# Reworked drain of the attention pipeline for the last batch: PE order, PSUM banks for the last exponents, and the final output projection and residual add

A Trainium2 kernel in raw Bass, reviewed for correctness before it was run.

## The reference

~~~python
import numpy as np
import jax
import jax.numpy as jnp
def _softmax(x, axis=-1):
    return jax.nn.softmax(x, axis=axis)
def _gelu(x):
    return jax.nn.gelu(x, approximate=True)
def _silu(x):
    return jax.nn.silu(x)
def _sigmoid(x):
    return jax.nn.sigmoid(x)
def _layernorm(x, axis=-1, eps=1e-05):
    m = jnp.mean(x, axis=axis, keepdims=True)
    v = jnp.var(x, axis=axis, keepdims=True)
    return (x - m) / jnp.sqrt(v + eps)
def _scatter_add(tgt, idx, src, axis=0):
    return tgt.at[idx].add(src)
def _segment_sum(src, seg, n):
    return jax.ops.segment_sum(src, seg, n)
kernel_name = 'mk_prb_d1_jaxref_r8_66ae17'
def setup_inputs(seed: int=0):
    np.random.seed(seed)
    _w = jnp.asarray
    def _L0_attn_setup():
        import jax, jax.numpy as jnp
        import numpy as np
        HIDDEN = 256
        HEADS = 16
        HEAD_DIM = HIDDEN // HEADS
        NEG = -10000000000.0
        key = jax.random.key(seed)
        k1, k2, k3 = jax.random.split(key, 3)
        x = jax.random.normal(k1, (2, 256, HIDDEN), dtype=jnp.float32)
        w_qkv = jax.random.normal(k2, (HIDDEN, 3 * HIDDEN), dtype=jnp.float32) / np.sqrt(HIDDEN)
        w_out = jax.random.normal(k3, (HIDDEN, HIDDEN), dtype=jnp.float32) / np.sqrt(HIDDEN)
        return {'x': x, 'w_qkv': w_qkv, 'w_out': w_out}
    _L0_attn_in = _L0_attn_setup()
    def _L0_ffn_setup():
        import jax, jax.numpy as jnp
        import numpy as np
        BF16 = jnp.bfloat16
        E4M3 = jnp.float8_e4m3fn
        FEATURES = 256
        HIDDEN = 1024
        B, S = (4, 256)
        def _qdot(x, w, out_dtype=BF16):
            return jnp.dot(x.astype(E4M3), w.astype(E4M3), preferred_element_type=out_dtype)
        key = jax.random.key(seed)
        k1, k2, k3 = jax.random.split(key, 3)
        x = jax.random.normal(k1, (B, S, FEATURES), dtype=BF16)
        w_gating = jax.random.normal(k2, (2, FEATURES, HIDDEN), dtype=jnp.float32) / np.sqrt(FEATURES)
        w_linear = jax.random.normal(k3, (HIDDEN, FEATURES), dtype=jnp.float32) / np.sqrt(HIDDEN)
        return {'x': x, 'w_gating': w_gating, 'w_linear': w_linear}
    _L0_ffn_in = _L0_ffn_setup()
    _d = {'L0_attn_x': _L0_attn_in['x'], 'L0_attn_w_qkv': _L0_attn_in['w_qkv'], 'L0_attn_w_out': _L0_attn_in['w_out'], 'L0_ffn_w_gating': _L0_ffn_in['w_gating'], 'L0_ffn_w_linear': _L0_ffn_in['w_linear']}
    _x0 = _d['L0_attn_x']
    _d['L0_attn_x'] = jax.random.normal(jax.random.fold_in(jax.random.key(seed), 1), (16, 256, 256), dtype=_x0.dtype)
    del _x0
    return _d
def reference(L0_attn_x, L0_attn_w_qkv, L0_attn_w_out, L0_ffn_w_gating, L0_ffn_w_linear):
    def _L0_attn_ref(x, w_qkv, w_out):
        import jax, jax.numpy as jnp
        import numpy as np
        HIDDEN = 256
        HEADS = 16
        HEAD_DIM = HIDDEN // HEADS
        NEG = -10000000000.0
        b, s, _ = x.shape
        qkv = x @ w_qkv
        qkv = qkv.reshape(b, s, 3, HEADS, HEAD_DIM)
        q, k, v = (qkv[:, :, 0], qkv[:, :, 1], qkv[:, :, 2])
        scale = jnp.sqrt(jnp.float32(HEAD_DIM)).astype(x.dtype)
        q = q / scale
        scores = jnp.einsum('bqhd,bkhd->bhqk', q, k)
        causal_mask = jnp.arange(s)[:, None] >= jnp.arange(s)[None, :]
        scores = jnp.where(causal_mask[None, None], scores, NEG)
        attn = jax.nn.softmax(scores, axis=-1)
        out = jnp.einsum('bhqk,bkhd->bqhd', attn, v).reshape(b, s, HIDDEN)
        return out @ w_out
    def _L0_ffn_ref(x, w_gating, w_linear):
        import jax, jax.numpy as jnp
        import numpy as np
        BF16 = jnp.bfloat16
        E4M3 = jnp.float8_e4m3fn
        FEATURES = 256
        HIDDEN = 1024
        B, S = (4, 256)
        def _qdot(x, w, out_dtype=BF16):
            return jnp.dot(x.astype(E4M3), w.astype(E4M3), preferred_element_type=out_dtype)
        ff_gate = _qdot(x, w_gating[0])
        gate_value = jax.nn.gelu(ff_gate)
        ff1 = _qdot(x, w_gating[1])
        activations = gate_value * ff1
        outputs = _qdot(activations, w_linear)
        return outputs
    x = L0_attn_x
    xn = _layernorm(x, axis=-1)
    x = x + _L0_attn_ref(xn, L0_attn_w_qkv, L0_attn_w_out) + _L0_ffn_ref(xn, L0_ffn_w_gating, L0_ffn_w_linear)
    return x
_drawn_inputs = setup_inputs
def setup_inputs(seed=0):
    import zlib
    import numpy as np
    out = dict(_drawn_inputs(seed))
    spreads = {}
    factors = {}
    for name, (base, spread) in spreads.items():
        noise = np.random.default_rng([zlib.crc32(name.encode()), seed]).standard_normal(out[name].shape)
        drawn = base * np.exp(spread * noise) if base else spread * noise
        out[name] = jnp.asarray(drawn.astype(out[name].dtype))
    for name, factor in factors.items():
        out[name] = (out[name] * factor).astype(out[name].dtype)
    return out
~~~

## The kernel before

This version passed the check below.

~~~python
from contextlib import ExitStack
import concourse.bass as bass
from concourse import mybir
F32 = mybir.dt.float32
F32R = mybir.dt.float32r
BF16 = mybir.dt.bfloat16
FP8 = mybir.dt.float8e4
ALU = mybir.AluOpType
ACT = mybir.ActivationFunctionType
AXIS_X = mybir.AxisListType.X
P = 128
EPS = 1e-5
MASKED = -1e30
def attention_ffn(nc, x, w_qkv, w_out, w_gating, w_linear, out):
    B, S, D = x.shape
    H = 16
    DH = D // H
    HID = w_linear.shape[0]
    KD = D // P
    TILES = B * S // P
    CT = 4
    C = CT * P
    CHUNKS = TILES // CT
    J = HID // P
    QT = S // P
    HG = 4
    PAIRS = H // 2
    UNITS = 6
    NB = 4
    ROW = P // 2 - 1
    WARM_UP = 30
    Q_SCALE = DH ** -0.5
    QLO, QHI, KHI, KLO = range(4)
    x_tiles = x.rearrange("b (t p) d -> p (b t) d", p=P)
    out_tiles = out.rearrange("b (t p) d -> b p t d", p=P)
    xt_store = nc.dram_tensor("xt_store", (B, P, 2 * KD, S), F32, kind="Internal").ap()
    ctx = ExitStack()
    with ctx:
        def sb(name, shape, dt):
            return ctx.enter_context(nc.sbuf_tensor(name, shape, dt))
        def sem(name):
            return ctx.enter_context(nc.semaphore(name))
        xres = sb("xres", [P, TILES, D], F32)
        stack = [sb(f"stack{i}", [P, PAIRS, 2, S], F32R) for i in range(NB)]
        arena = sb("arena", [P, UNITS, 2, 512], F32)
        wg_raw = arena[:, :, :, :].rearrange("p n e b -> p (n e b)")[:, 0:2 * KD * HID].rearrange("p (g k n) -> p g k n", g=2, k=KD)
        wl_raw = arena[:, :, :, :].rearrange("p n e b -> p (n e b)")[:, 2 * KD * HID:2 * KD * HID + J * D].rearrange("p (j n) -> p j n", j=J)
        w_raw = sb("w_raw", [P, KD, 4 * D], F32)
        wq_part = sb("wq_part", [P, 2, KD, 4 * D], F32R)
        wg8 = sb("wg8", [P, 2, KD, HID], FP8)
        wl8 = sb("wl8", [P, J, D], FP8)
        xn = sb("xn", [P, CT, D], F32)
        xt_part = sb("xt_part", [P, 2, KD, C], F32R)
        x8_spare = arena[:, 2, 0, 0:KD * C // 4].bitcast(FP8).rearrange("p (k t) -> p k t", k=KD)
        act_spare = arena[:, 3, :, :].rearrange("p e b -> p (e b)").bitcast(FP8).rearrange("p (j t) -> p j t", j=J)
        x8 = [sb("x8", [P, KD, C], FP8), x8_spare]
        gate = sb("gate", [P, 2, C], BF16)
        act8 = [sb("act8", [P, J, C], FP8), act_spare]
        ffn = sb("ffn", [P, 2, 2, D], BF16)
        stats = sb("stats", [P, CT, 6], F32)
        mean_var = sb("mean_var", [P, CT, 2], F32)
        var_eps = sb("var_eps", [P, CT], F32)
        rstd = sb("rstd", [P, CT], F32)
        minus_half = sb("minus_half", [P, CT], F32)
        ident = sb("ident", [P, P], F32)
        zeros = sb("zeros", [2 * DH, S], F32)
        causal = sb("causal", [P, QT, P], BF16)
        masked = sb("masked", [P, 3, 512], BF16)
        xs = [sb(f"xs{i}", [P, 2, KD, S], F32R) for i in range(2)]
        qk_part = sb("qk_part", [P, 2, 4, S], F32R)
        v_aug = [sb(f"v_aug{i}", [P, QT, H, 2 * DH], F32) for i in range(3)]
        row_max = sb("row_max", [P, 2, QT, H], F32)
        neg_max = [sb(f"neg_max{i}", [PAIRS, S], F32R) for i in range(2)]
        qk_raw = w_raw[:, 1, :].rearrange("p (g a s) -> p g a s", g=2, a=2)
        y = [w_raw[:, 0, i * QT * D:(i + 1) * QT * D].rearrange("p (t d) -> p t d", t=QT) for i in range(2)]
        r_den = sb("r_den", [P, H], F32)
        ot_raw = xn[:, 2:4, :]
        o_norm = sb("o_norm", [P, S], F32)
        ot_part = xt_part[:, :, :, 0:S]
        ps = ctx.enter_context(nc.psum_tensor("ps", [P, 8, 512], F32))
        max_ps, exp_ps, pv_ps, misc = ps[:, 0:3, :], ps[:, 3:5, :], ps[:, 5, :], ps[:, 6:8, :]
        o_by_q = pv_ps
        gate_ps, up_ps = [max_ps[:, 0, :], max_ps[:, 1, :]], [max_ps[:, 2, :], pv_ps]
        down_ps, xt_ps = [exp_ps[:, 0, :], exp_ps[:, 1, :]], [misc[:, 0, :], misc[:, 1, :]]
        x0_in = [sem(f"x0_in{i}") for i in range(2)]
        x_in = [sem(f"x_in{i}") for i in range(CHUNKS - 1)]
        wg_in = [sem(f"wg_in{i}") for i in range(2)]
        wl_in, wq_in = sem("wl_in"), sem("wq_in")
        wg_cast = [sem(f"wg_cast{i}") for i in range(2)]
        wl_cast, wq_scaled, wq_hi_done, wq_split = sem("wl_cast"), sem("wq_scaled"), sem("wq_hi_done"), sem("wq_split")
        const_step, consts = sem("const_step"), sem("consts")
        stats_step, stats_done, eps_added, rstd_done, xn_done = sem("stats_step"), sem("stats_done"), sem("eps_added"), sem("rstd_done"), sem("xn_done")
        xt_ready, xt_hi, x8_done, xt_lo, xt_stored = sem("xt_ready"), sem("xt_hi"), sem("x8_done"), sem("xt_lo"), sem("xt_stored")
        gate_ready, up_ready, gelu_done, act_done = sem("gate_ready"), sem("up_ready"), sem("gelu_done"), sem("act_done")
        down_ready, ffn_done, residual_done = sem("down_ready"), sem("ffn_done"), sem("residual_done")
        xs_in = [sem(f"xs_in{i}") for i in range(2)]
        qk_ready = [sem(f"qk_ready{i}") for i in range(2)]
        qk_hi = [sem(f"qk_hi{i}") for i in range(2)]
        qk_lo = [sem(f"qk_lo{i}") for i in range(2)]
        v_ones, stack_zero, stack_ones = sem("v_ones"), sem("stack_zero"), sem("stack_ones")
        v_ready, v_done = sem("v_ready"), sem("v_done")
        stacked = [sem(f"stacked{i}") for i in range(2)]
        max_ready, max_done = sem("max_ready"), sem("max_done")
        qk_copied = [sem(f"qk_copied{i}") for i in range(2)]
        maxt_ready = [sem(f"maxt_ready{i}") for i in range(2)]
        neg_done = [sem(f"neg_done{i}") for i in range(2)]
        neg_in = [sem(f"neg_in{i}") for i in range(2)]
        exp_ready, exp_done = sem("exp_ready"), sem("exp_done")
        p_masked = [sem(f"p_masked{i}") for i in range(2)]
        pv_ready, o_by_q_done = sem("pv_ready"), sem("o_by_q_done")
        den_done, o_norm_done = sem("den_done"), sem("o_norm_done")
        ot_ready, ot_hi, ot_lo, ot_used = sem("ot_ready"), sem("ot_hi"), sem("ot_lo"), sem("ot_used")
        y_copied, y_done = sem("y_copied"), sem("y_done")
        y_stored = [sem(f"y_stored{i}") for i in range(2)]
        block = ctx.enter_context(nc.Block())
        def at(c, n):
            return isinstance(c, int) and c == n
        def by_head(w, which):
            return w.rearrange("p (g j u d) -> p g u d j", g=2, u=2, d=DH) if which < 2 else w
        def by_row(w, which):
            return w.rearrange("p (g u d j) -> p g u d j", g=2, u=2, d=DH) if which < 2 else w
        def settled(eng):
            eng.nop(nofuse=True)
        def has(b):
            return 0 <= b < B
        @block.sync
        def _(sp):
            def load_x(c, n, done):
                sp.dma_start(xres[:, c * CT:(c + n) * CT, :], x_tiles[:, c * CT:(c + n) * CT, :]).then_inc(done, 16)
            for i in range(2):
                half = slice(i * CT // 2, (i + 1) * CT // 2)
                sp.dma_start(xres[:, half, :], x_tiles[:, half, :]).then_inc(x0_in[i], 16)
            def load_wg(i):
                half = slice(i * HID // 2, (i + 1) * HID // 2)
                sp.dma_start(wg_raw[:, :, :, half].rearrange("p g k n -> p (g k) n"),
                             w_gating.rearrange("g (k p) n -> p (g k) n", p=P)[:, :, half]).then_inc(wg_in[i], 16)
            load_wg(0)
            load_x(1, 1, x_in[0])
            load_wg(1)
            sp.dma_start(wl_raw, w_linear.rearrange("(j p) n -> p j n", p=P)).then_inc(wl_in, 16)
            load_x(2, 1, x_in[1])
            load_x(3, 1, x_in[2])
            def store_xt(c):
                sp.wait_ge(xt_lo, KD * (c + 1))
                for i in range(C // S):
                    sp.dma_start(xt_store[bass.ds(c * (C // S) + i, 1)].rearrange("b p k s -> (b p) k s"),
                                 xt_part[:, :, :, i * S:(i + 1) * S].rearrange("p a k s -> p (a k) s").bitcast(F32)
                                 ).then_inc(xt_stored, 16)
            store_xt(0)
            sp.dma_start(w_raw[:, :, 0:3 * D], w_qkv.rearrange("(k p) n -> p k n", p=P)).then_inc(wq_in, 16)
            sp.dma_start(w_raw[:, :, 3 * D:4 * D], w_out.rearrange("(k p) n -> p k n", p=P)).then_inc(wq_in, 16)
            load_x(4, 1, x_in[3])
            for c in range(1, CHUNKS - 3):
                store_xt(c)
                if c + 4 < CHUNKS:
                    load_x(c + 4, 1, x_in[c + 3])
                if c == 1:
                    sp.wait_ge(v_ones, 4)
                sp.dma_start(stack[c - 1][3:P:4, :, :, :].rearrange("p j a s -> p (j a) s").bitcast(F32),
                             zeros[:, :].unsqueeze(1).broadcast_to([2 * DH, 2 * PAIRS, S])).then_inc(stack_zero, 16)
            sp.wait_ge(stack_zero, 16 * NB)
            for i in range(NB):
                sp.dma_start(stack[i][ROW:P:64, :, 1, :].bitcast(F32),
                             v_aug[0][0:2, 0, 0:PAIRS, :].rearrange("p h e -> p (h e)").unsqueeze(1).broadcast_to([2, PAIRS, S])
                             ).then_inc(stack_ones, 16)
            def load_xs(b):
                if b >= 2:
                    sp.wait_ge(v_ready, b - 1)
                if b == 2:
                    sp.wait_ge(xt_stored, 16 * B)
                sp.dma_start(xs[b % 2][:, :, :, :].rearrange("p a k s -> p (a k) s").bitcast(F32),
                             xt_store[b]).then_inc(xs_in[b % 2], 16)
            def fill_stack(b, g):
                sp.wait_ge(qk_lo[g], b + 1)
                if b >= NB:
                    sp.wait_ge(exp_ready, UNITS * (b - NB) + 3 * (g + 1))
                half = slice(4 * g, 4 * g + 4)
                for slot, parts in enumerate((slice(QHI, KLO), slice(QHI, KLO + 1, 2), slice(QLO, KLO, 2))):
                    sp.dma_start(stack[b % NB][slot:P:4, half, :, :].bitcast(F32),
                                 qk_part[:, g, parts, :].bitcast(F32)).then_inc(stacked[g], 16)
            def place_max(b, c):
                sp.wait_ge(neg_done[c], b + 1)
                sp.dma_start(stack[b % NB][ROW:P:64, 4 * c:4 * c + 4, 0, :].bitcast(F32),
                             neg_max[c][:, :].bitcast(F32)).then_inc(neg_in[c], 16)
            def store_y(b):
                sp.wait_ge(y_done, b + 1)
                sp.dma_start(out_tiles[b], y[b % 2][:, :, :]).then_inc(y_stored[b % 2], 16)
            sp.wait_ge(xt_stored, 16 * (B - 6))
            load_xs(0)
            load_xs(1)
            for c in range(CHUNKS - 3, CHUNKS):
                store_xt(c)
            for g in range(2):
                fill_stack(0, g)
            load_xs(2)
            sp.wait_ge(stack_ones, 16 * NB)
            for g in range(2):
                fill_stack(1, g)
            for s in range(B + 5):
                if s >= 2 and has(s):
                    fill_stack(s, 1)
                if has(s - 1):
                    place_max(s - 1, 1)
                if s >= 1 and has(s + 1):
                    fill_stack(s + 1, 0)
                if has(s + 3):
                    load_xs(s + 3)
                if has(s - 4):
                    store_y(s - 4)
                if has(s):
                    place_max(s, 0)
            for i in range(2):
                sp.wait_ge(y_stored[i], 16 * (B // 2))
        @block.gpsimd
        def _(pool):
            chain = [0]
            def link(ins):
                chain[0] += 1
                ins.then_inc(const_step, 1)
                pool.wait_ge(const_step, chain[0])
            nc.gpsimd.memset(minus_half[:], -0.5)
            nc.gpsimd.memset(ident[:], 0.0)
            link(nc.gpsimd.memset(causal[:], 0.0))
            link(nc.gpsimd.affine_select(ident[:], ident[:], pattern=[[1, P]], compare_op=ALU.not_equal, fill=1.0,
                                         base=0, channel_multiplier=-1))
            nc.gpsimd.affine_select(causal[:, 1, :], causal[:, 1, :], pattern=[[-1, P]], compare_op=ALU.is_ge,
                                    fill=MASKED, base=0, channel_multiplier=1).then_inc(consts, 1)
            def find_rstd(c):
                pool.wait_ge(stats_done, c + 1)
                settled(pool)
                nc.gpsimd.tensor_scalar(var_eps[:], mean_var[:, :, 1], EPS, None, ALU.add).then_inc(eps_added, 1)
                pool.wait_ge(eps_added, c + 1)
                nc.gpsimd.tensor_tensor(rstd[:], var_eps[:], minus_half[:], ALU.pow).then_inc(rstd_done, 1)
            find_rstd(0)
            find_rstd(1)
            def add_ffn(c, i):
                pool.wait_ge(ffn_done, 2 * c + i + 1)
                t = c * CT + 2 * i
                nc.gpsimd.tensor_tensor(xres[:, t:t + 2, :], xres[:, t:t + 2, :], ffn[:, i], ALU.add).then_inc(residual_done, 1)
            nc.gpsimd.memset(zeros[:, :], 0.0).then_inc(v_ones, 1)
            nc.gpsimd.memset(v_aug[2][:, :, :, :], 1.0).then_inc(v_ones, 1)
            def split_qk(b, g):
                pool.wait_ge(qk_hi[g], b + 1)
                nc.gpsimd.tensor_tensor(qk_part[:, g, QLO:KLO + 1:3, :], qk_raw[:, g, :, :], qk_part[:, g, QHI:KLO, :].bitcast(F32),
                                        ALU.subtract).then_inc(qk_lo[g], 1)
            for c in range(CHUNKS):
                if c == 1:
                    pool.wait_ge(wq_in, 32)
                    nc.gpsimd.tensor_scalar(w_raw[:, :, 0:D], w_raw[:, :, 0:D], Q_SCALE, None, ALU.mult).then_inc(wq_scaled, 1)
                if c >= 2:
                    add_ffn(c - 2, 1)
                if c >= 1 and c < CHUNKS - 1:
                    add_ffn(c - 1, 0)
                if c < CHUNKS - 2:
                    find_rstd(c + 2)
            split_qk(0, 0)
            split_qk(0, 1)
            add_ffn(CHUNKS - 2, 0)
            split_qk(1, 0)
            split_qk(1, 1)
            add_ffn(CHUNKS - 2, 1)
            add_ffn(CHUNKS - 1, 0)
            add_ffn(CHUNKS - 1, 1)
            def mask(b, n):
                pool.wait_ge(exp_done, UNITS * b + n + 1)
                width = P if n % 3 == 0 else 2 * P
                diag = arena[:, n, :, :].rearrange("p e (h q) -> p (e h) q", q=width)[:, :, 0:P]
                nc.gpsimd.affine_select(diag, diag, pattern=[[0, 1024 // width], [1, P]], compare_op=ALU.is_ge, fill=0.0,
                                        base=0, channel_multiplier=-1).then_inc(p_masked[n // 3], 1)
            def split_ot(b, c):
                pool.wait_ge(ot_hi, 2 * b + c + 1)
                nc.gpsimd.tensor_tensor(ot_part[:, 1, c, :], ot_raw[:, c, :], ot_part[:, 0, c, :].bitcast(F32),
                                        ALU.subtract).then_inc(ot_lo, 1)
            def add_x(b):
                pool.wait_ge(y_copied, b + 1)
                nc.gpsimd.tensor_tensor(y[b % 2][:, :, :], y[b % 2][:, :, :], xres[:, b * QT:(b + 1) * QT, :], ALU.add).then_inc(y_done, 1)
            for s in range(B + 5):
                if has(s - 2):
                    mask(s - 2, 5)
                if has(s - 3):
                    split_ot(s - 3, 1)
                if s >= 1 and has(s + 1):
                    split_qk(s + 1, 0)
                if has(s - 1):
                    mask(s - 1, 1)
                    mask(s - 1, 2)
                if has(s - 4):
                    add_x(s - 4)
                if s >= 1 and has(s + 1):
                    split_qk(s + 1, 1)
                if has(s - 1):
                    mask(s - 1, 3)
                    mask(s - 1, 4)
                if has(s - 2):
                    split_ot(s - 2, 0)
                if has(s):
                    mask(s, 0)
        @block.vector
        def _(dve):
            def tile(c, i):
                return xres[:, bass.ds(c * CT + i, 1), :].rearrange("p a d -> p (a d)")
            def find_stats(c, i):
                if at(c, 0) and i % 2 == 0:
                    dve.wait_ge(x0_in[i // 2], 16)
                elif i == 0:
                    dve.wait_ge(x_in[c - 1], 16)
                ins = nc.vector.bn_stats(stats[:, i, :], tile(c, i))
                if i == CT - 1:
                    ins.then_inc(stats_step, 1)
            def aggregate(c):
                dve.wait_ge(stats_step, c + 1)
                settled(dve)
                for i in range(CT):
                    last = nc.vector.bn_aggr(mean_var[:, i, :], stats[:, i, :])
                last.then_inc(stats_done, 1)
            def normalize(c, i):
                if i == 0:
                    dve.wait_ge(rstd_done, c + 1)
                    if not at(c, 0):
                        dve.wait_ge(xt_ready, KD * c)
                ins = nc.vector.tensor_scalar(xn[:, i, :], tile(c, i), mean_var[:, i, 0:1], rstd[:, i:i + 1],
                                              ALU.subtract, ALU.mult)
                if i == CT - 1:
                    ins.then_inc(xn_done, 1)
            def split_xt(c, k):
                dve.wait_ge(xt_hi, KD * c + k + 1)
                nc.vector.tensor_tensor(xt_part[:, 1, k, :], xt_ps[k], xt_part[:, 0, k, :].bitcast(F32),
                                        ALU.subtract).then_inc(xt_lo, 1)
            for i in range(2):
                nc.vector.memset(v_aug[i][:, :, :, :], 1.0).then_inc(v_ones, 1)
            for i in range(CT):
                find_stats(0, i)
            aggregate(0)
            for i in range(CT):
                normalize(0, i)
            dve.wait_ge(wg_in[0], 16)
            half = slice(0, HID // 2)
            nc.vector.tensor_copy(wg8[:, :, :, half], wg_raw[:, :, :, half], saturate=False).then_inc(wg_cast[0], 1)
            for i in range(CT):
                find_stats(1, i)
            aggregate(1)
            def split_wq(i, k):
                cols = slice(i * D, (i + 1) * D)
                dve.wait_ge(wq_hi_done, KD * i + k + 1)
                nc.vector.tensor_tensor(by_row(wq_part[:, 1, k, cols], i), by_head(w_raw[:, k, cols], i),
                                        by_row(wq_part[:, 0, k, cols].bitcast(F32), i), ALU.subtract).then_inc(wq_split, 1)
            def activate(c, j):
                dve.wait_ge(gelu_done, J * c + j + 1)
                dve.wait_ge(up_ready, J * c + j + 1)
                if c >= 2 and j == 0:
                    dve.wait_ge(down_ready, 2 * (c - 1))
                nc.vector.tensor_tensor(act8[c % 2][:, j, :], up_ps[j % 2], gate[:, j % 2, :], ALU.mult, saturate=False).then_inc(act_done, 1)
            for c in range(CHUNKS):
                for j in range(J):
                    activate(c, j)
                    if c == 0 and j == 0:
                        half = slice(HID // 2, HID)
                        dve.wait_ge(wg_in[1], 16)
                        nc.vector.tensor_copy(wg8[:, 1, :, half], wg_raw[:, 1, :, half], saturate=False).then_inc(wg_cast[1], 1)
                    if c == 0 and j in (1, 2):
                        split_xt(0, j - 1)
                    if c < CHUNKS - 1 and j < CT:
                        normalize(c + 1, j)
                    if c < CHUNKS - 2 and j in (4, 5):
                        find_stats(c + 2, 2 * j - 8)
                        find_stats(c + 2, 2 * j - 7)
                    if c < CHUNKS - 2 and j == 6:
                        aggregate(c + 2)
                    if 2 <= c <= 5 and j in (1, 2):
                        split_wq(c - 2, j - 1)
                    if c < CHUNKS - 1 and j in (6, 7):
                        split_xt(c + 1, j - 6)
            def find_max(b, n):
                dve.wait_ge(max_ready, UNITS * b + n + 1)
                if n == 0 and b >= 2:
                    dve.wait_ge(maxt_ready[1], b - 1)
                heads, qt = (4, 0) if n % 3 == 0 else (2, 1)
                width = 512 // heads
                j0 = n // 3 * 4 + (n % 3 - 1) * 2 if qt else n // 3 * 4
                for u in range(2):
                    place = (2 * (UNITS * b + n) + u) % 3
                    for i in range(heads):
                        col = PAIRS * (n // 3) + 4 * u + j0 % 4 + i
                        last = nc.vector.tensor_tensor_reduce(
                            masked[:, place, i * width:(i + 1) * width], max_ps[:, place, i * width:(i + 1) * width],
                            causal[:, 1 - qt:2, :].rearrange("p a k -> p (a k)"), 1.0, -3e38,
                            ALU.add, ALU.max, row_max[:, b % 2, qt, col:col + 1])
                    last.then_inc(max_done, 1)
            def o_to_rows(b, c):
                dve.wait_ge(pv_ready, 2 * b + c + 1)
                nc.vector.transpose(o_by_q, pv_ps).then_inc(o_by_q_done, 1)
            def normalize_o(b, c):
                done = 2 * b + c + 1
                o = o_by_q.rearrange("p (k e) -> p k e", e=2 * DH)
                dve.wait_ge(o_by_q_done, done)
                nc.vector.reciprocal(r_den[:, :], o[:, :, DH]).then_inc(den_done, 1)
                dve.wait_ge(den_done, done)
                nc.vector.tensor_tensor(o_norm[:, :].rearrange("p (k u d) -> p u k d", u=2, d=DH),
                                        o.rearrange("p (u k) e -> p u k e", u=2)[:, :, :, 0:DH],
                                        r_den[:, :].rearrange("p (u k) -> p u k", u=2).unsqueeze(3).broadcast_to([P, 2, S // 32, DH]),
                                        ALU.mult).then_inc(o_norm_done, 1)
                dve.wait_ge(o_norm_done, done)
                if b >= 1:
                    dve.wait_ge(ot_lo, done - 2)
                nc.vector.transpose(ot_raw[:, c, :], o_norm[:, :]).then_inc(ot_ready, 1)
            for s in range(B + 3):
                if has(s - 1):
                    find_max(s - 1, 5)
                if has(s - 2):
                    o_to_rows(s - 2, 0)
                if has(s):
                    find_max(s, 0)
                    find_max(s, 1)
                if has(s - 2):
                    normalize_o(s - 2, 0)
                if has(s):
                    find_max(s, 2)
                if has(s - 2):
                    o_to_rows(s - 2, 1)
                if has(s):
                    find_max(s, 3)
                    find_max(s, 4)
                if has(s - 2):
                    normalize_o(s - 2, 1)
        @block.scalar
        def _(act):
            def cast_xt(c, k):
                act.wait_ge(xt_ready, KD * c + k + 1)
                nc.scalar.copy(x8[c % 2][:, k, :], xt_ps[k], saturate=False).then_inc(x8_done, 1)
            def round_xt(c, k):
                if c >= 1 and k == 0:
                    act.wait_ge(xt_stored, 16 * (C // S) * c)
                nc.scalar.copy(xt_part[:, 0, k, :], xt_ps[k]).then_inc(xt_hi, 1)
            def gelu(c, j):
                act.wait_ge(gate_ready, J * c + j + 1)
                if c >= 1 or j >= 2:
                    act.wait_ge(act_done, J * c + j - 1)
                nc.scalar.activation(gate[:, j % 2, :], gate_ps[j % 2], ACT.Gelu_apprx_tanh).then_inc(gelu_done, 1)
            def copy_ffn(c, i):
                act.wait_ge(down_ready, 2 * c + i + 1)
                if c >= 1:
                    act.wait_ge(residual_done, 2 * c + i - 1)
                nc.scalar.copy(ffn[:, i], down_ps[i].rearrange("p (t d) -> p t d", t=2)).then_inc(ffn_done, 1)
            def round_wq(i, k):
                if i == k == 0:
                    act.wait_ge(wq_scaled, 1)
                cols = slice(i * D, (i + 1) * D)
                nc.scalar.copy(by_row(wq_part[:, 0, k, cols], i), by_head(w_raw[:, k, cols], i)).then_inc(wq_hi_done, 1)
            def copy_qk(b, g):
                act.wait_ge(qk_ready[g], b + 1)
                if b >= 1:
                    act.wait_ge(qk_lo[g], b)
                nc.scalar.copy(qk_raw[:, g, :, :], misc[:, 1, :].rearrange("p (a s) -> p a s", a=2)).then_inc(qk_copied[g], 1)
            def round_qk(b, g):
                act.wait_ge(qk_copied[g], b + 1)
                if b >= 1:
                    act.wait_ge(stacked[g], 48 * b)
                nc.scalar.copy(qk_part[:, g, QHI:KLO, :], qk_raw[:, g, :, :]).then_inc(qk_hi[g], 1)
            def evacuate_v(b):
                act.wait_ge(v_ready, b + 1)
                if b < 3:
                    act.wait_ge(v_ones, 3)
                else:
                    act.wait_ge(pv_ready, 2 * (b - 2))
                nc.scalar.copy(v_aug[b % 3][:, :, :, 0:DH], misc[:, 0, :].rearrange("p (t h d) -> p t h d", t=QT, h=H)).then_inc(v_done, 1)
            def negate_max(b, c):
                act.wait_ge(maxt_ready[c], b + 1)
                if b >= 1:
                    act.wait_ge(neg_in[c], 16 * b)
                nc.scalar.mul(neg_max[c][:, :], misc[0:PAIRS, 1 - c, 0:S], -1.0).then_inc(neg_done[c], 1)
            def exponent(b, n):
                act.wait_ge(exp_ready, UNITS * b + n + 1)
                if b >= 1 and n % 3 == 0:
                    act.wait_ge(pv_ready, 2 * (b - 1) + n // 3 + 1)
                nc.scalar.activation(arena[:, n, :, :], exp_ps, ACT.Exp).then_inc(exp_done, 1)
            def round_ot(b, c):
                act.wait_ge(ot_ready, 2 * b + c + 1)
                if b == 0:
                    act.wait_ge(xt_stored, 16 * B)
                else:
                    act.wait_ge(ot_used, 2 * b + c - 1)
                nc.scalar.copy(ot_part[:, 0, c, :], ot_raw[:, c, :]).then_inc(ot_hi, 1)
            def copy_y(b):
                act.wait_ge(ot_used, 2 * b + 2)
                if b >= 2:
                    act.wait_ge(y_stored[b % 2], 16 * (b // 2))
                nc.scalar.copy(y[b % 2][:, :, :], misc[:, 0, :].rearrange("p (t d) -> p t d", t=QT)).then_inc(y_copied, 1)
            act.wait_ge(consts, 1)
            nc.scalar.activation(gate[:, 0, 0:CT], ident[:, 0:CT], ACT.Gelu_apprx_tanh)
            for k in range(KD):
                cast_xt(0, k)
            for c in range(CHUNKS):
                for j in range(J):
                    gelu(c, j)
                    if c == 0 and j in (0, 1):
                        round_xt(0, j)
                    if c == 0 and j == 1:
                        half = slice(HID // 2, HID)
                        act.wait_ge(wg_in[1], 16)
                        nc.scalar.copy(wg8[:, 0, :, half], wg_raw[:, 0, :, half], saturate=False).then_inc(wg_cast[1], 1)
                    if c == 0 and j >= J // 2:
                        rows = slice(2 * j - J, 2 * j - J + 2)
                        act.wait_ge(wl_in, 16)
                        nc.scalar.copy(wl8[:, rows, :], wl_raw[:, rows, :], saturate=False).then_inc(wl_cast, 1)
                    if c >= 2 and j == 0:
                        copy_ffn(c - 2, 1)
                    if 2 <= c <= 5 and j in (1, 2):
                        round_wq(c - 2, j - 1)
                    if c >= 1 and j == 4:
                        copy_ffn(c - 1, 0)
                    if c < CHUNKS - 1 and j in (5, 6):
                        cast_xt(c + 1, j - 5)
                    if c < CHUNKS - 1 and j in (6, 7):
                        round_xt(c + 1, j - 6)
                    if c == CHUNKS - 1 and j in (1, 3, 4, 6):
                        b, g = divmod((1, 3, 4, 6).index(j), 2)
                        copy_qk(b, g)
                        round_qk(b, g)
                    if c == CHUNKS - 1 and j == 2:
                        evacuate_v(0)
            copy_ffn(CHUNKS - 2, 1)
            for s in range(B + 4):
                if has(s - 1):
                    negate_max(s - 1, 1)
                    exponent(s - 1, 1)
                if has(s - 3):
                    round_ot(s - 3, 1)
                if s >= 1 and has(s + 1):
                    copy_qk(s + 1, 1)
                if has(s - 1):
                    exponent(s - 1, 2)
                if s == 0:
                    for i in range(2):
                        copy_ffn(CHUNKS - 1, i)
                if has(s + 1):
                    evacuate_v(s + 1)
                if has(s - 1):
                    exponent(s - 1, 3)
                if has(s):
                    negate_max(s, 0)
                if has(s - 2):
                    round_ot(s - 2, 0)
                if has(s - 1):
                    exponent(s - 1, 4)
                if s >= 1 and has(s + 1):
                    round_qk(s + 1, 1)
                if has(s - 1):
                    exponent(s - 1, 5)
                if has(s - 3):
                    copy_y(s - 3)
                if has(s + 2):
                    copy_qk(s + 2, 0)
                if has(s):
                    exponent(s, 0)
                if has(s + 2):
                    round_qk(s + 2, 0)
        @block.tensor
        def _(pe):
            def transpose_x(c, k):
                if k == 0:
                    pe.wait_ge(xn_done, c + 1)
                if c >= 1:
                    pe.wait_ge(xt_lo, KD * (c - 1) + k + 1)
                for i in range(CT):
                    last = nc.tensor.transpose(xt_ps[k][:, i * P:(i + 1) * P], xn[:, i, k * P:(k + 1) * P], ident[:])
                last.then_inc(xt_ready, 1)
            def keep_warm(n):
                for i in range(n):
                    nc.tensor.transpose(gate_ps[1][:, 0:P], ident[:], ident[:])
            def gate_and_up(c, j):
                if j == 0:
                    pe.wait_ge(x8_done, KD * (c + 1))
                if c == 0 and j == J // 2:
                    pe.wait_ge(wg_cast[1], 2)
                if c >= 1 or j >= 2:
                    pe.wait_ge(gelu_done, J * c + j - 1)
                for k in range(KD):
                    last = nc.tensor.matmul(gate_ps[j % 2], wg8[:, 0, k, j * P:(j + 1) * P], x8[c % 2][:, k, :],
                                            start=(k == 0), stop=(k == KD - 1))
                last.then_inc(gate_ready, 1)
                if c >= 1 or j >= 2:
                    pe.wait_ge(act_done, J * c + j - 1)
                for k in range(KD):
                    last = nc.tensor.matmul(up_ps[j % 2], wg8[:, 1, k, j * P:(j + 1) * P], x8[c % 2][:, k, :],
                                            start=(k == 0), stop=(k == KD - 1))
                last.then_inc(up_ready, 1)
            def down(c, piece):
                i, t, second = piece // 4, piece // 2 % 2, piece % 2
                if piece == 0:
                    pe.wait_ge(act_done, J * (c + 1))
                    if c == 0:
                        pe.wait_ge(wl_cast, J // 2)
                if piece % 4 == 0 and c >= 1:
                    pe.wait_ge(ffn_done, 2 * (c - 1) + i + 1)
                tok = (2 * i + t) * P
                for j in range(J // 2 * second, J // 2 * (second + 1)):
                    last = nc.tensor.matmul(down_ps[i][:, t * D:(t + 1) * D], act8[c % 2][:, j, tok:tok + P], wl8[:, j, :],
                                            start=(j == 0), stop=(j == J - 1))
                if piece % 4 == 3:
                    last.then_inc(down_ready, 1)
            TERMS = [(a, z, kt) for a, z in ((0, 0), (0, 1), (1, 0)) for kt in range(KD)]
            def project_qk(b, u):
                if u == 0:
                    pe.wait_ge(xs_in[b % 2], 16 * (b // 2 + 1))
                for s in range(2):
                    col = s * D + u * P
                    for i, (a, z, kt) in enumerate(TERMS):
                        last = nc.tensor.matmul(misc[:, 1, s * S:(s + 1) * S], wq_part[:, a, kt, col:col + P],
                                                xs[b % 2][:, z, kt, :], start=(i == 0), stop=(i == len(TERMS) - 1))
                last.then_inc(qk_ready[u], 1)
            def project_v(b):
                for t in range(QT):
                    for i, (a, z, kt) in enumerate(TERMS):
                        last = nc.tensor.matmul(misc[:, 0, t * D:(t + 1) * D], xs[b % 2][:, z, kt, t * P:(t + 1) * P],
                                                wq_part[:, a, kt, 2 * D:3 * D], start=(i == 0), stop=(i == len(TERMS) - 1))
                last.then_inc(v_ready, 1)
            pe.wait_ge(consts, 1)
            keep_warm(WARM_UP)
            for k in range(KD):
                transpose_x(0, k)
            keep_warm(12)
            pe.wait_ge(wg_cast[0], 1)
            for c in range(CHUNKS):
                for j in range(J):
                    gate_and_up(c, j)
                    if c >= 1:
                        down(c - 1, j)
                    if c < CHUNKS - 1 and j in (4, 5):
                        transpose_x(c + 1, j - 4)
                    if c == CHUNKS - 1:
                        if j == 0:
                            pe.wait_ge(wq_split, 4 * KD)
                            pe.wait_ge(xt_lo, KD * CHUNKS)
                            project_qk(0, 0)
                        if j == 1:
                            project_v(0)
                        if j == 2:
                            pe.wait_ge(qk_copied[0], 1)
                            project_qk(0, 1)
                        if j == 3:
                            pe.wait_ge(qk_copied[1], 1)
                            project_qk(1, 0)
                        if j == 5:
                            pe.wait_ge(qk_copied[0], 2)
                            project_qk(1, 1)
            def max_scores(b, n):
                unit = UNITS * b + n
                st = stack[b % NB]
                if n % 3 == 0:
                    pe.wait_ge(stacked[n // 3], 48 * (b + 1))
                if 2 * unit - 1 >= 1:
                    pe.wait_ge(max_done, 2 * unit - 1)
                heads, qt = (4, 0) if n % 3 == 0 else (2, 1)
                width = 512 // heads
                j0 = n // 3 * 4 + (n % 3 - 1) * 2 if qt else n // 3 * 4
                for i in range(heads):
                    for u in range(2):
                        rows = slice(64 * u, 64 * u + ROW)
                        last = nc.tensor.matmul(max_ps[:, (2 * unit + u) % 3, i * width:(i + 1) * width],
                                                st[rows, j0 + i, 0, qt * P:(qt + 1) * P], st[rows, j0 + i, 1, 0:width],
                                                start=True, stop=True)
                last.then_inc(max_ready, 1)
            def exp_scores(b, n):
                unit = UNITS * b + n
                st = stack[b % NB]
                if n % 3 == 0:
                    pe.wait_ge(neg_in[n // 3], 16 * (b + 1))
                if unit == 0:
                    pe.wait_ge(ffn_done, 2 * CHUNKS)
                if unit >= 1:
                    pe.wait_ge(exp_done, unit)
                heads, kt = (4, 1) if n % 3 == 0 else (2, 0)
                width = 512 // heads
                j0 = n // 3 * 4 if kt else n // 3 * 4 + (n % 3 - 1) * 2
                for i in range(heads):
                    for u in range(2):
                        rows = slice(64 * u, 64 * u + ROW + 1)
                        last = nc.tensor.matmul(exp_ps[:, u, i * width:(i + 1) * width],
                                                st[rows, j0 + i, 1, kt * P:(kt + 1) * P], st[rows, j0 + i, 0, kt * P:S],
                                                start=True, stop=True)
                last.then_inc(exp_ready, 1)
            def times_v(b, c):
                va = v_aug[b % 3]
                pe.wait_ge(p_masked[c], 3 * (b + 1))
                if c == 0:
                    pe.wait_ge(v_done, b + 1)
                if 2 * b + c >= 1:
                    pe.wait_ge(o_norm_done, 2 * b + c)
                for u in range(2):
                    for kt in range(QT):
                        for i in range(HG):
                            if kt == 0:
                                cols = arena[:, 3 * c + 1 + i // 2, u, i % 2 * S:(i % 2 + 1) * S]
                            else:
                                cols = arena[:, 3 * c, u, i * P:(i + 1) * P]
                            last = nc.tensor.matmul(pv_ps[32 * i:32 * i + 32, u * S + kt * P:(u + 1) * S],
                                                    va[:, kt, 2 * (HG * c + i) + u, :], cols,
                                                    start=(kt == 0), stop=(kt == QT - 1), tile_position=(0, 32 * i),
                                                    skip_group_check=True)
                last.then_inc(pv_ready, 1)
            def transpose_max(b, c):
                pe.wait_ge(max_done, 2 * UNITS * b + UNITS * (c + 1))
                for t in range(QT):
                    last = nc.tensor.transpose(misc[0:PAIRS, 1 - c, t * P:(t + 1) * P],
                                               row_max[:, b % 2, t, PAIRS * c:PAIRS * (c + 1)], ident[:])
                last.then_inc(maxt_ready[c], 1)
            def project_out(b, c):
                pe.wait_ge(ot_lo, 2 * b + c + 1)
                for t in range(QT):
                    for i, (a, z) in enumerate(((0, 0), (0, 1), (1, 0))):
                        last = nc.tensor.matmul(misc[:, 0, t * D:(t + 1) * D], ot_part[:, z, c, t * P:(t + 1) * P],
                                                wq_part[:, a, c, 3 * D:4 * D], start=(c == t == i == 0), stop=(c == 1 and i == 2),
                                                skip_group_check=True)
                last.then_inc(ot_used, 1)
            pe.wait_ge(gelu_done, J * CHUNKS)
            for s in range(B + 4):
                if has(s - 1):
                    exp_scores(s - 1, 0)
                if has(s):
                    max_scores(s, 0)
                if s == 0:
                    for piece in range(4):
                        down(CHUNKS - 1, piece)
                if has(s - 1):
                    pe.wait_ge(*((y_copied, s - 3) if s >= 4 else (v_done, s + 1)))
                    transpose_max(s - 1, 1)
                if s >= 1 and has(s + 1):
                    pe.wait_ge(qk_copied[0], s + 2)
                    project_qk(s + 1, 1)
                if has(s):
                    max_scores(s, 1)
                if s == 0:
                    for piece in range(4, 8):
                        down(CHUNKS - 1, piece)
                if has(s - 1):
                    exp_scores(s - 1, 1)
                if has(s + 1):
                    pe.wait_ge(*((neg_done[1], s) if s >= 1 else (v_done, 1)))
                    project_v(s + 1)
                if has(s - 1):
                    exp_scores(s - 1, 2)
                if has(s):
                    max_scores(s, 2)
                if has(s - 2):
                    times_v(s - 2, 1)
                if has(s - 1):
                    exp_scores(s - 1, 3)
                if has(s):
                    max_scores(s, 3)
                    pe.wait_ge(qk_copied[1], min(s + 2, B))
                    transpose_max(s, 0)
                if has(s - 3):
                    pe.wait_ge(*((v_done, s + 2) if has(s + 1) else (neg_done[1], s) if has(s - 1) else (y_copied, s - 3)))
                    project_out(s - 3, 0)
                if has(s - 1):
                    exp_scores(s - 1, 4)
                if has(s):
                    max_scores(s, 4)
                if has(s - 3):
                    project_out(s - 3, 1)
                if has(s + 2):
                    pe.wait_ge(neg_done[0], s + 1)
                    project_qk(s + 2, 0)
                if has(s - 1):
                    exp_scores(s - 1, 5)
                if has(s):
                    max_scores(s, 5)
                if has(s - 1):
                    times_v(s - 1, 0)
_INS = ["L0_attn_x", "L0_attn_w_qkv", "L0_attn_w_out", "L0_ffn_w_gating", "L0_ffn_w_linear"]
_OUTS = [((16, 256, 256), "float32")]
def kernel(**inputs):
    import numpy as _np
    import concourse.bacc as _bacc
    from concourse import mybir as _mybir
    from concourse.bass_utils import run_bass_kernel_spmd as _run
    nc = _bacc.Bacc("TRN2", target_bir_lowering=False, num_devices=1)
    arrays, args = {}, []
    for name in _INS:
        a = _np.ascontiguousarray(inputs[name])
        arrays[f"in_{name}_dram"] = a
        args.append(nc.dram_tensor(f"in_{name}_dram", a.shape, _mybir.dt.from_np(a.dtype), kind="ExternalInput").ap())
    for i, (shape, dtype) in enumerate(_OUTS):
        dt = _mybir.dt.from_np(_np.dtype(dtype))
        args.append(nc.dram_tensor(f"out_{i}_dram", shape, dt, kind="ExternalOutput").ap())
    attention_ffn(nc, *args)
    r = _run(nc, [arrays], core_ids=[0])
    got = tuple(r.results[0][f"out_{i}_dram"] for i in range(len(_OUTS)))
    return got[0]
~~~

## The change

The change shortens the end of the kernel, where the pipeline has no further batches to overlap. The last batch's exponent scores alternate between `exp_ps` and the now idle `max_ps` banks, and the PE tail is written out so that ready projections come earlier. The last `split_ot` and the last residual add move to the idle VectorE, which reads the projection straight from PSUM. Each 128-row half of the last output sits in its own bank and is stored as soon as it is finished.

~~~diff
--- before.py
+++ after.py
@@ -111,9 +111,12 @@
         den_done, o_norm_done = sem("den_done"), sem("o_norm_done")
         ot_ready, ot_hi, ot_lo, ot_used = sem("ot_ready"), sem("ot_hi"), sem("ot_lo"), sem("ot_used")
         y_copied, y_done = sem("y_copied"), sem("y_done")
         y_stored = [sem(f"y_stored{i}") for i in range(2)]
+        out_ready, y_last = sem("out_ready"), sem("y_last")
         block = ctx.enter_context(nc.Block())
+        def exp_banks(b, n):
+            return max_ps[:, 0:2, :] if b == B - 1 and n in (2, 4) else exp_ps
         def at(c, n):
             return isinstance(c, int) and c == n
         def by_head(w, which):
             return w.rearrange("p (g j u d) -> p g u d j", g=2, u=2, d=DH) if which < 2 else w
@@ -182,10 +185,15 @@
                 sp.wait_ge(neg_done[c], b + 1)
                 sp.dma_start(stack[b % NB][ROW:P:64, 4 * c:4 * c + 4, 0, :].bitcast(F32),
                              neg_max[c][:, :].bitcast(F32)).then_inc(neg_in[c], 16)
             def store_y(b):
-                sp.wait_ge(y_done, b + 1)
-                sp.dma_start(out_tiles[b], y[b % 2][:, :, :]).then_inc(y_stored[b % 2], 16)
+                if b == B - 1:
+                    for t in range(QT):
+                        sp.wait_ge(y_last, t + 1)
+                        sp.dma_start(out_tiles[b][:, t, :], y[b % 2][:, t, :]).then_inc(y_stored[b % 2], 16)
+                else:
+                    sp.wait_ge(y_done, b + 1)
+                    sp.dma_start(out_tiles[b], y[b % 2][:, :, :]).then_inc(y_stored[b % 2], 16)
             sp.wait_ge(xt_stored, 16 * (B - 6))
             load_xs(0)
             load_xs(1)
             for c in range(CHUNKS - 3, CHUNKS):
@@ -209,9 +217,9 @@
                     store_y(s - 4)
                 if has(s):
                     place_max(s, 0)
             for i in range(2):
-                sp.wait_ge(y_stored[i], 16 * (B // 2))
+                sp.wait_ge(y_stored[i], 16 * (B // 2 + i * (QT - 1)))
         @block.gpsimd
         def _(pool):
             chain = [0]
             def link(ins):
@@ -276,16 +284,16 @@
                 nc.gpsimd.tensor_tensor(y[b % 2][:, :, :], y[b % 2][:, :, :], xres[:, b * QT:(b + 1) * QT, :], ALU.add).then_inc(y_done, 1)
             for s in range(B + 5):
                 if has(s - 2):
                     mask(s - 2, 5)
-                if has(s - 3):
+                if has(s - 3) and s - 3 < B - 1:
                     split_ot(s - 3, 1)
                 if s >= 1 and has(s + 1):
                     split_qk(s + 1, 0)
                 if has(s - 1):
                     mask(s - 1, 1)
                     mask(s - 1, 2)
-                if has(s - 4):
+                if has(s - 4) and s - 4 < B - 1:
                     add_x(s - 4)
                 if s >= 1 and has(s + 1):
                     split_qk(s + 1, 1)
                 if has(s - 1):
@@ -421,8 +429,14 @@
                     find_max(s, 3)
                     find_max(s, 4)
                 if has(s - 2):
                     normalize_o(s - 2, 1)
+            dve.wait_ge(ot_hi, 2 * B)
+            nc.vector.tensor_tensor(ot_part[:, 1, 1, :], ot_raw[:, 1, :], ot_part[:, 0, 1, :].bitcast(F32), ALU.subtract).then_inc(ot_lo, 1)
+            dve.wait_ge(y_stored[1], 16 * (B // 2 - 1))
+            for t in range(QT):
+                dve.wait_ge(out_ready, t + 1)
+                nc.vector.tensor_tensor(y[1][:, t, :], misc[:, t, 0:D], xres[:, (B - 1) * QT + t, :], ALU.add).then_inc(y_last, 1)
         @block.scalar
         def _(act):
             def cast_xt(c, k):
                 act.wait_ge(xt_ready, KD * c + k + 1)
@@ -471,9 +485,9 @@
             def exponent(b, n):
                 act.wait_ge(exp_ready, UNITS * b + n + 1)
                 if b >= 1 and n % 3 == 0:
                     act.wait_ge(pv_ready, 2 * (b - 1) + n // 3 + 1)
-                nc.scalar.activation(arena[:, n, :, :], exp_ps, ACT.Exp).then_inc(exp_done, 1)
+                nc.scalar.activation(arena[:, n, :, :], exp_banks(b, n), ACT.Exp).then_inc(exp_done, 1)
             def round_ot(b, c):
                 act.wait_ge(ot_ready, 2 * b + c + 1)
                 if b == 0:
                     act.wait_ge(xt_stored, 16 * B)
@@ -545,9 +559,9 @@
                 if s >= 1 and has(s + 1):
                     round_qk(s + 1, 1)
                 if has(s - 1):
                     exponent(s - 1, 5)
-                if has(s - 3):
+                if has(s - 3) and s - 3 < B - 1:
                     copy_y(s - 3)
                 if has(s + 2):
                     copy_qk(s + 2, 0)
                 if has(s):
@@ -666,17 +680,23 @@
                 if n % 3 == 0:
                     pe.wait_ge(neg_in[n // 3], 16 * (b + 1))
                 if unit == 0:
                     pe.wait_ge(ffn_done, 2 * CHUNKS)
-                if unit >= 1:
+                if b == B - 1 and n in (2, 4):
+                    pe.wait_ge(max_done, 2 * UNITS * B)
+                    if n == 4:
+                        pe.wait_ge(exp_done, unit - 1)
+                elif b == B - 1 and n in (3, 5):
+                    pe.wait_ge(exp_done, unit - 1)
+                elif unit >= 1:
                     pe.wait_ge(exp_done, unit)
                 heads, kt = (4, 1) if n % 3 == 0 else (2, 0)
                 width = 512 // heads
                 j0 = n // 3 * 4 if kt else n // 3 * 4 + (n % 3 - 1) * 2
                 for i in range(heads):
                     for u in range(2):
                         rows = slice(64 * u, 64 * u + ROW + 1)
-                        last = nc.tensor.matmul(exp_ps[:, u, i * width:(i + 1) * width],
+                        last = nc.tensor.matmul(exp_banks(b, n)[:, u, i * width:(i + 1) * width],
                                                 st[rows, j0 + i, 1, kt * P:(kt + 1) * P], st[rows, j0 + i, 0, kt * P:S],
                                                 start=True, stop=True)
                 last.then_inc(exp_ready, 1)
             def times_v(b, c):
@@ -706,15 +726,22 @@
                 last.then_inc(maxt_ready[c], 1)
             def project_out(b, c):
                 pe.wait_ge(ot_lo, 2 * b + c + 1)
                 for t in range(QT):
+                    if b == B - 1:
+                        y_ps, first = misc[:, t, 0:D], c == 0
+                    else:
+                        y_ps, first = misc[:, 0, t * D:(t + 1) * D], c == t == 0
                     for i, (a, z) in enumerate(((0, 0), (0, 1), (1, 0))):
-                        last = nc.tensor.matmul(misc[:, 0, t * D:(t + 1) * D], ot_part[:, z, c, t * P:(t + 1) * P],
-                                                wq_part[:, a, c, 3 * D:4 * D], start=(c == t == i == 0), stop=(c == 1 and i == 2),
+                        last = nc.tensor.matmul(y_ps, ot_part[:, z, c, t * P:(t + 1) * P],
+                                                wq_part[:, a, c, 3 * D:4 * D], start=(first and i == 0), stop=(c == 1 and i == 2),
                                                 skip_group_check=True)
-                last.then_inc(ot_used, 1)
+                    if b == B - 1 and c == 1:
+                        last.then_inc(out_ready, 1)
+                if not (b == B - 1 and c == 1):
+                    last.then_inc(ot_used, 1)
             pe.wait_ge(gelu_done, J * CHUNKS)
-            for s in range(B + 4):
+            for s in range(B):
                 if has(s - 1):
                     exp_scores(s - 1, 0)
                 if has(s):
                     max_scores(s, 0)
@@ -766,8 +793,27 @@
                 if has(s):
                     max_scores(s, 5)
                 if has(s - 1):
                     times_v(s - 1, 0)
+            exp_scores(B - 1, 0)
+            pe.wait_ge(y_copied, B - 3)
+            transpose_max(B - 1, 1)
+            pe.wait_ge(neg_done[1], B)
+            project_out(B - 3, 0)
+            exp_scores(B - 1, 1)
+            project_out(B - 3, 1)
+            exp_scores(B - 1, 2)
+            times_v(B - 2, 1)
+            for n in range(3, UNITS):
+                exp_scores(B - 1, n)
+            times_v(B - 1, 0)
+            pe.wait_ge(y_copied, B - 2)
+            project_out(B - 2, 0)
+            project_out(B - 2, 1)
+            times_v(B - 1, 1)
+            pe.wait_ge(y_copied, B - 1)
+            project_out(B - 1, 0)
+            project_out(B - 1, 1)
 _INS = ["L0_attn_x", "L0_attn_w_qkv", "L0_attn_w_out", "L0_ffn_w_gating", "L0_ffn_w_linear"]
 _OUTS = [((16, 256, 256), "float32")]
 def kernel(**inputs):
     import numpy as _np
~~~

## The check

The check is the build for the chip, then a run in the instruction-level simulator with its race detector on. The run must end, and the outputs must be finite and agree with the reference within bounds. The ways it can end:

A. it passes
B. a data race: two accesses to the same memory (SBUF, PSUM or DRAM) that nothing orders, a PSUM bank conflict among them
C. a semaphore race: a wait that different increments can meet, or an increment or clear that is not ordered with a wait and can change what the wait sees
D. deadlock or hang: instructions wait on each other for ever, whether the build finds the cycle, the simulator stops, or the run times out
E. NaN or inf turns up in an output or on the way
F. wrong values: finite, but they differ from the reference by more than the check allows
G. a read of memory that was never written or still holds another tile's data, or an access out of bounds
H. the build refuses the kernel: no space, an operand or instruction that the hardware rules do not allow, or a check of the builder such as low-precision accumulation
I. the chip stops the program with an error

## The review, before the run

B=16, UNITS=6, QT=2, so the last batch is b=15 with units 90..95.

**Exponent banks.** Units 92 and 94 use `max_ps[:, 0:2, :]`; the others use `exp_ps`.
- Unit 92 waits for `max_done` 2·6·16=192, the total, so every `find_max` read is over.
- Unit 93 waits for `exp_done` 92, which covers unit 91, the previous `exp_ps` user.
- Unit 94 waits for 93, which covers unit 92. Unit 95 waits for 94, which covers unit 93.
- The two values of `u` still go to different banks, and ACT reads through the same `exp_banks`. Safe.

**Tail order on PE.**
- `project_out(13,0)` follows `neg_done[1]` 16 and `y_copied` 13, so misc bank 0 is free.
- `project_out(13,1)` needs `ot_lo` 28. That needs `round_ot(13,1)`, which ACT runs after `exponent(15,1)`. `exp_scores(15,1)` is issued before it, so there is no cycle.
- `round_ot(14,0)` needs `ot_used` 27, which comes from `project_out(13,0)`, already issued.
- `copy_y(13)` follows `exponent(15,5)` and needs `ot_used` 28. PE asks for `y_copied` 14 only after that point.
- `times_v(15,1)` needs mask(15,5) and `o_norm_done` 31. Both are reachable. No deadlock found.

**Last projection.**
- `misc[:, t, 0:D]` gives each t its own bank, with `start` on i=0 of c=0 in each.
- Bank 7 was last read by `negate_max(15,0)`, which is ordered through `neg_in[0]` 256. Bank 6 is ordered by `y_copied` 15.
- DVE reads bank 6 after `out_ready` 1 while PE writes bank 7, so there is no bank collision.
- `ot_used` stops at 31, and its largest wait is 30.

**Output buffer and stores.**
- y[1] is rewritten after `y_stored[1]` 112, which is seven stores (b=1..13).
- The end waits are 128 and 16·(8+1)=144. They match 8 stores, and 7+2 stores.
- `y_last` has only DVE as producer. Slices are [128,256] on both sides.
- DVE's read of `xres` is ordered after `add_ffn` through mask, `times_v` and `pv_ready`.

**VectorE's `split_ot(15,1)` operands.** `dve.wait_ge(ot_hi, 2 * B)` covers `ot_raw` and the high part. ACT waited for `ot_used` 30 before that, so the old `ot_part[:, 1, 1, :]` has been read. The data operands are safe.

**Its semaphore is the least trusted place.** `ot_lo` now has two producers. Pool makes increments 1..31, the last in `split_ot(15,0)`. DVE makes one more.

PE's `pe.wait_ge(ot_lo, 2 * b + c + 1)` in `project_out(15,0)` asks for 31. It is meant to see Pool's last write.

Before its increment, DVE needs `ot_hi` 32, hence `round_ot(15,1)`, `copy_y(14)` and `times_v(15,1)`. Those prove from Pool only mask(15,5) and `split_ot(14,1)`, that is `ot_lo` 30. `normalize_o(15,1)` waits for `done-2`, also 30. Nothing DVE or ACT waits for covers Pool's `add_x(13)` followed by `split_ot(15,0)`.

Nor does DVE's increment come after PE's wait. It depends on `times_v(15,1)`, which precedes that wait on PE.

So with `ot_lo` at 30, either engine's increment can lift it to 31. If DVE's comes first, PE reads `ot_part[:, 1, 0, :]` before Pool has written it. Simulated timing very likely has Pool first, which keeps the values right but does not order the two.

The older shared semaphores differ. `wg_cast[1]` is waited for at its full count of 2. All four `v_ones` increments are already ordered before ACT's wait for 3. The new `y_last` avoids this mixing for `y_done`; `ot_lo` has no such split.

**Numerics and build.** The arithmetic is unchanged. The DVE add has one PSUM input. Two extra semaphores bring the total to about 81.

Chances: A 22%, B 7%, C 63%, D 2%, E 1%, F 2%, G 1%, H 2%, I 0%.

Forecast: C

## The result

The version failed with a semaphore race.

~~~text
SemaphoreRace: DVE (I-2121) increments semaphore 173:ot_lo from 31 to 32 and is not ordered after PE (I-6799)'s wait for it >= 31, which can be met by Pool (I-819) (incremented it to 31) and also by this update: on hardware the wait may pass after either.
~~~

## The repair

A later version passed the same check. Against the failing version:

~~~diff
--- before.py
+++ after.py
@@ -112,7 +112,7 @@
         ot_ready, ot_hi, ot_lo, ot_used = sem("ot_ready"), sem("ot_hi"), sem("ot_lo"), sem("ot_used")
         y_copied, y_done = sem("y_copied"), sem("y_done")
         y_stored = [sem(f"y_stored{i}") for i in range(2)]
-        out_ready, y_last = sem("out_ready"), sem("y_last")
+        ot_lo_last, out_ready, y_last = sem("ot_lo_last"), sem("out_ready"), sem("y_last")
         block = ctx.enter_context(nc.Block())
         def exp_banks(b, n):
             return max_ps[:, 0:2, :] if b == B - 1 and n in (2, 4) else exp_ps
@@ -431,7 +431,7 @@
                 if has(s - 2):
                     normalize_o(s - 2, 1)
             dve.wait_ge(ot_hi, 2 * B)
-            nc.vector.tensor_tensor(ot_part[:, 1, 1, :], ot_raw[:, 1, :], ot_part[:, 0, 1, :].bitcast(F32), ALU.subtract).then_inc(ot_lo, 1)
+            nc.vector.tensor_tensor(ot_part[:, 1, 1, :], ot_raw[:, 1, :], ot_part[:, 0, 1, :].bitcast(F32), ALU.subtract).then_inc(ot_lo_last, 1)
             dve.wait_ge(y_stored[1], 16 * (B // 2 - 1))
             for t in range(QT):
                 dve.wait_ge(out_ready, t + 1)
@@ -725,7 +725,10 @@
                                                row_max[:, b % 2, t, PAIRS * c:PAIRS * (c + 1)], ident[:])
                 last.then_inc(maxt_ready[c], 1)
             def project_out(b, c):
-                pe.wait_ge(ot_lo, 2 * b + c + 1)
+                if 2 * b + c < 2 * B - 1:
+                    pe.wait_ge(ot_lo, 2 * b + c + 1)
+                else:
+                    pe.wait_ge(ot_lo_last, 1)
                 for t in range(QT):
                     if b == B - 1:
                         y_ps, first = misc[:, t, 0:D], c == 0
~~~

## Which parts matter

Each of these was run through the same check:

- only the part of the repair at lines 115 to 115 (from `out_ready, y_last = sem("out_ready"), sem("y_last")`) of the failing version: failed with a semaphore race, as before
- the repair without its part at lines 434 to 434 (from `nc.vector.tensor_tensor(ot_part[:, 1, 1, :], ot_raw[:, 1, :], ot_part[`) of the failing version: failed with a semaphore race, as before
- the repair without its part at lines 728 to 728 (from `pe.wait_ge(ot_lo, 2 * b + c + 1)`) of the failing version: deadlocked ("DeadlockException: Deadlock detected! / simulate(): machine quiescent with 19 timeline(s) still parked — deadlock: /   core 0 I-2124: parked on SemWait { wait: SyncWait { sync_type: semaphore, id: 180, ant_name: Some("out_ready"), wait_mode: sem_ge_imm, wait_value: Some(1), wait_reg: None }, receive_overhead_ns: 7 }")

## Why

**The fault.** The change gives `ot_lo` a second producer. Before it, Pool's `split_ot` made all 32 increments in program order. Now Pool skips the last one with `if has(s - 3) and s - 3 < B - 1:`, and DVE makes it with `nc.vector.tensor_tensor(ot_part[:, 1, 1, :], ...).then_inc(ot_lo, 1)`.

With B=16, Pool makes 16 increments for c=0 and 15 for c=1. That is 31, and the last of them comes from `split_ot(15,0)`. DVE adds one.

PE's `pe.wait_ge(ot_lo, 2 * b + c + 1)` asks for 31 in `project_out(15,0)` and for 32 in `project_out(15,1)`. The wait for 32 needs every increment, so it has one meaning. The wait for 31 needs 30 earlier increments plus either of the last two.

**Why the two are not ordered.** DVE increments after `dve.wait_ge(ot_hi, 2 * B)`, that is, after `round_ot(15,1)` on ACT. On ACT that follows `copy_y(14)`, which waits for `ot_used` 30 and so for `ot_lo` 30, which is `split_ot(14,1)`.

On Pool, `add_x(13)` and `split_ot(15,0)` still follow `split_ot(14,1)`, and nothing before DVE's increment waits for either. Nor does DVE wait for PE to pass the wait for 31. `times_v(15,1)`, the last PE work that DVE's increment depends on, stands before that wait in PE order.

The message says this. In the simulated run Pool lifted `ot_lo` to 31 and DVE then took it "from 31 to 32", but DVE's update "is not ordered after PE (I-6799)'s wait for it >= 31" and could also have met it. PE's wait for 30 is not affected, because it precedes the chain that leads to DVE's increment.

**The repair.** Two edits do the work together:
- DVE's subtract increments `ot_lo_last`, so Pool is again the only producer of `ot_lo`.
- `project_out` waits for `ot_lo_last` 1 in its last call, and for `ot_lo` in all the others.

The declaration `ot_lo_last, out_ready, y_last = ...` is needed to name the semaphore, but on its own it leaves the same failure.

Without the edit to DVE's line, a semaphore race remains. DVE still raises `ot_lo`, and PE still waits for 31 on it.

Without the edit to PE's wait, the run deadlocks. In PE order, the wait for `ot_lo` 32 in `project_out(15,1)` stands before the matmuls that increment `out_ready`. Pool gives only 31, so by this count PE stops there. In DVE order, `dve.wait_ge(out_ready, t + 1)` follows the subtract. It is the only code that waits on `out_ready`, and value 1 is its t=0 trip. The printed part of the message shows this waiter; PE's own parked wait is not printed.

This is a cure. After the repair, `ot_lo` 31 can only mean that Pool has written `ot_part[:, 1, 0, :]`, and `ot_lo_last` 1 that DVE has written `ot_part[:, 1, 1, :]`.

The repair leaves the alternating exponent banks, the unrolled PE tail, `out_ready`, `y_last` and the split stores as they were, and that version passes. None of them had to change.

**Not settled.** No run shows DVE's increment arriving first. Making DVE wait for `ot_lo` 31 before its subtract might also remove the race; not run.

## On a chip

It could do harm: if Pool fell behind by `add_x(13)` and `split_ot(15,0)`, DVE's increment could release PE while `ot_part[:, 1, 0, :]` still held batch 14's low part, and batch 15's output would be projected from a mismatched correction term. The Trainium skill's page "Trainium Architecture — The Big Picture" says that engines run their own instruction streams and synchronise only through semaphores; the missing order itself is read from the code. How likely that timing is, and whether the error would exceed the check's bounds, nothing shown says.

## The review in hindsight

The review forecast C and named the semaphore, the wait and both producers. The step that decided it was following DVE's increment backward and asking how far it proves Pool to have got: "that is `ot_lo` 30", while PE's wait asks for 31.

It also checked the other way out, whether DVE's increment comes after PE's wait, and closed it with the position of `times_v(15,1)` in PE order. The message states the second half outright, and its "may pass after either" agrees with the first.

Its guess that simulated timing has Pool first agrees with "from 31 to 32" in the message.

The data side, which it judged safe, is supported by the repair. That version passes with only the semaphore changed, so the banks, stores and tail order needed no edit.

The contrast with waits at a full count was useful as well. It shows why the wait for 32 needs no more, while the wait for 31 needs either an order between the producers or DVE's increment to come after that wait, and both are missing here, although both waits stand on the same line of code.

## What to carry to other kernels

When the last trip of a loop moves to another engine, check every semaphore that the moved instruction increments, since it may now have two producers. A wait for the full total can be met only after every increment, as long as nothing clears the semaphore. For each wait below the total, show that the new producer's increment comes after that wait, or that it comes after the increment the wait was meant to see (this second way was not run here), or, as with `v_ones` in this kernel, that all the increments are already ordered before the wait. If none of these holds, give the new producer its own semaphore and move the matching wait with it: here, moving only one of the two left either the race or a deadlock.
